# A change to a kernel

A Trainium2 kernel in raw Bass. Each change is traced through the code before it is run; then its result is given, and at the end why.

## The inputs

From the reference program:

~~~python
kernel_name = 'mk_metaformer_d1_conv_nchw384_r4_7182b7'
~~~

The reference program's inputs, by name, type and shape:

~~~text
x: float32 [32, 96, 56, 56]
L0_conv_Wf: float32 [384, 96]
L0_conv_bf: float32 [384]
L0_conv_Wv: float32 [384, 96]
L0_conv_bv: float32 [384]
L0_conv_Wp: float32 [96, 384]
L0_conv_bp: float32 [96]
L0_conv_sim_alpha: float32 [1]
L0_conv_sim_beta: float32 [1]
L0_ffn_W1: float32 [384, 96]
L0_ffn_b1: float32 [384]
L0_ffn_W2: float32 [96, 384]
L0_ffn_b2: float32 [96]
~~~

## The kernel

This version passes the check below. Parts that the changes do not touch are left out, as marked.

~~~python
import numpy as np
import concourse.bass as bass
from concourse import mybir
from contextlib import ExitStack
IMAGES, C, SIDE = 32, 96, 56
PIX = SIDE * SIDE
QS = SIDE // 2
QN = QS * QS
HEADS, HD, CENTERS = 8, 48, 16
D = HEADS * HD
HM = HEADS * CENTERS
ROWS_T = 4
T = QS // ROWS_T
TN = ROWS_T * QS
PW = QS // 4
BN = TN + CENTERS
HALF = PIX // 2
TA = 4
NA, NB = TA * TN, (T - TA) * TN
GROUPS, GSIZE = 5, IMAGES // 5
GQ = GSIZE * 4
XB = 4
BODY = 2 * XB
BODIES = GQ // BODY
F = 4 * C
FC = F // 128
G1, G2 = F // GROUPS, C // GROUPS
HT = QN // 2
BTILES = 6
VN = 2 * C + 2
EPS_C, EPS_T, EPS_Q, QB = 1e-6, 1e-5, 1e-5, 128.0
QCLIP = float(np.float32(QB - EPS_Q))
NORM_FLOOR = 1e-24
START = 16
LOADS = 14
POOL_SETS = 6
DVE_SUMS, DVE_SIGNS, DVE_ALL = 4, 20, 24
CONSTS = {}
def shape_constants():
    parts = {"ident": np.eye(128), "ones": np.ones((128, 128))}
    j, m = np.meshgrid(np.arange(HM), np.arange(HM), indexing="ij")
    same = j // CENTERS == m // CENTERS
    parts["first"] = np.where(same & (j < m), 1.0, 0.0) - np.eye(HM)
    back = np.zeros((128, T, BN))
    back[:, :, 0:TN] = np.eye(128)[:, None, 0:TN]
    for t in range(T):
        for p in range(TN):
# ... lines 48 to 55 left out
    at = 0
    for name, a in parts.items():
        CONSTS[name] = (at, a.shape[1])
        at += a.shape[1]
    return np.concatenate([a.astype(np.float32) for a in parts.values()], 1)
SHAPE_CONSTANTS = shape_constants()
def build(nc, x, Wf, bf, Wv, bv, Wp, bp, alpha, beta, W1, b1, W2, b2, consts, out):
    f32, f16, bf16 = mybir.dt.float32, mybir.dt.float16, mybir.dt.bfloat16
    ALU, ACT, AX = mybir.AluOpType, mybir.ActivationFunctionType, mybir.AxisListType
    MAX = bass.bass_isa.ReduceOp.max
    ctx = ExitStack()
    with ctx:
        def sb(name, shape, dt=f32):
            return ctx.enter_context(nc.sbuf_tensor(name, shape, dt))
        def sem(name):
            return ctx.enter_context(nc.semaphore(name))
        ps = ctx.enter_context(nc.psum_tensor("ps", [128, 8, 512], f32))
        xbuf = sb("xbuf", [C, XB, HALF])
        tok = sb("tok", [C + 2, GQ, 2, QN], f16)
        tq = sb("tq", [C, 2, QN])
        xnT = sb("xnT", [TN, 4, T, C + 1])
# ... lines 77 to 83 left out
        Q = sb("Q", [C + 1, 2, HM])
# ... lines 85 to 96 left out
        hmul = sb("hmul", [HM, 2])
        a1 = sb("a1", [HM, C])
        aggp = sb("aggp", [HM, C])
        nT = sb("nT", [TN, 2, T, C + 2])
        st = {s: sb(f"st_{s}", [TN, 2, T, 6]) for s in "xt"}
        mo = {s: sb(f"mo_{s}", [TN, 2, 10, T]) for s in "xt"}
        hmax = sb("hmax", [128, GQ * 2 * FC])
        ymax = sb("ymax", [C, GQ * 2])
        gam = sb("gam", [128, 2, 2])
        den = sb("den", [128, 2, 2])
        scale = sb("scale", [128, 2])
        turns = sb("turns", [128, 11 * FC * HT // 2])
        cst = sb("cst", [128, SHAPE_CONSTANTS.shape[1]])
        ident16 = sb("ident16", [128, 128], bf16)
        first16 = sb("first16", [HM, HM], bf16)
        halfpow = sb("halfpow", [128, HM])
        wf = sb("wf", [C, 4, C + 1])
        wfT = sb("wfT", [C + 1, D])
        V = sb("V", [C + 1, 4, VN])
# ... lines 116 to 122 left out
        def const(name, rows=128):
            at, n = CONSTS[name]
            return cst[0:rows, at:at + n]
        def bank(b, rows, n, at=0):
            return ps[0:rows, b, at:at + n]
        def pair(b, rows, n):
            return ps[0:rows, b:b + 2, :].rearrange("p b n -> p (b n)")[:, 0:n]
        ident, ones = const("ident"), const("ones")
        backm = const("back", TN).rearrange("p (t n) -> p t n", t=T)
        y32 = tok[:, :, :, :].rearrange("p q s n -> p (q s n)").bitcast(f32).rearrange("p (q n) -> p q n", n=QN)
# ... lines 133 to 139 left out
        def early(rows, *shape):
            n = int(np.prod(shape))
            a = y32.rearrange("p q n -> p (q n)")[0:rows, room[0]:room[0] + n]
            room[0] += n
            names = "abc"[:len(shape)]
            return a.rearrange(f"p ({' '.join(names)}) -> p {' '.join(names)}", **dict(zip(names, shape)))
# ... lines 146 to 149 left out
        NAMES = """x_side x_T x_stats x_sum x_dif x_m2 x_half x_d2 x_v x_var x_rstd x_shift x_norm0 x_norm xn_ps0 xn_ps xn_copied0 xn_copied cen_x cen_f cen_bd
# ... lines 151 to 154 left out
        S = {n: sem("s_" + n) for n in NAMES}
        f_ps, f_sq = sem("f_ps"), sem("f_sq")
        h_ps, h_max = sem("h_ps"), sem("h_max")
        bh_ps, b_gelu, b_high, b_hi, b_mid, b_lo, by_ps, b_y, b_ymax = (
            sem(n) for n in ("bh_ps", "b_gelu", "b_high", "b_hi", "b_mid", "b_lo", "by_ps", "b_y", "b_ymax"))
        STARTED = list(S.values()) + [f_ps, f_sq, h_ps, h_max, bh_ps, b_gelu, b_high, b_hi, b_mid, b_lo, by_ps, b_y, b_ymax]
        x_in = [sem(f"x_in{j}") for j in range(XB)]
        t_out = [sem(f"t_out{j}") for j in range(XB)]
        waited = sem("waited")
        f_in = [sem(f"f_in{i}") for i in range(2)]
        f_out = [sem(f"f_out{i}") for i in range(2)]
        g_max, g_all, g_eps, g_rec, g_scale = (sem(n) for n in ("g_max", "g_all", "g_eps", "g_rec", "g_scale"))
        w_loaded, pe_set, dve_set, pool_set = sem("w_loaded"), sem("pe_set"), sem("dve_set"), sem("pool_set")
        BANKS = ((0, TA, 0, NA, "0"), (TA, T, NA, QN, ""))
        def done(eng, name, q):
            eng.wait_ge(S[name], q + (START + 1))
        X, M, A, R = 3, 2, 1, 0
        FFN, FINAL = "ffn", "final"
        def pipeline(eng, g, part, steps):
            left_out = {"first": FINAL, "middle": None, "last": FFN}[part]
            steps = [s[:3] for s in steps if left_out is None or left_out not in s]
            def slots(js, body, runs):
                for j in js:
                    for phase, lag, step in steps:
                        d = j - lag + phase
                        if runs(j - lag, d):
                            step(d % BODY, g * GQ + body * BODY + d, body * BODY + d, g * BODIES + body + d // BODY)
            if part == "last":
                slots(range(BODY + 1), 0, lambda n, d: n >= 0 and d < BODY)
                return
            slots(range(-X if part == "first" else 0, BODY), 0, lambda n, d: d >= 0 and (n >= 0 or part == "first"))
            with eng.Fori(1, BODIES) as b:
                slots(range(BODY), b, lambda n, d: True)
            slots([BODY], BODIES - 1, lambda n, d: n < BODY)
        def second_pass(eng, g, steps):
            def slots(js, body, runs):
                for j in js:
                    for lag, step in steps:
                        d = j - lag
                        if runs(d):
                            step(d % BTILES, g * (2 * GQ) + body * BTILES + d, body * (BTILES // 2) + d // 2)
            bodies = 2 * GQ // BTILES
            slots(range(BTILES), 0, lambda d: d >= 0)
            with eng.Fori(1, bodies) as b:
                slots(range(BTILES), b, lambda d: True)
            slots(range(BTILES, BTILES + max(lag for lag, _ in steps)), bodies - 1, lambda d: d < BTILES)
        def y_tile(k, place):
            return y32[0:C, bass.ds(place, 1), k % 2 * HT:(k % 2 + 1) * HT].rearrange("c a n -> c (a n)")
        def image_rows(k, lo=0, n=QS):
            v = xbuf[:, k // 2, :].rearrange("c (r w) -> c r w", w=SIDE)
            return v[:, lo:lo + n, k % 2 * QS:(k % 2 + 1) * QS]
        def heads(ap):
            return ap.rearrange("p (h m) -> p h m", m=CENTERS)
        def over_centers(ap):
            return ap.unsqueeze(2).broadcast_to([TN, T * HEADS, CENTERS])
        block = ctx.enter_context(nc.Block())
        @block.sync
        def _(sp):
# ... lines 213 to 232 left out
            def half(a, image, j):
                return a[bass.ds(image + j // 2, 1), j % 2, :, :].rearrange("a c n -> c (a n)")
            def load(src, image, j):
                sp.dma_start(xbuf[:, j, :], half(src, image, j)).then_inc(x_in[j], 16)
            def store(image, j):
                sp.dma_start(half(o_half, image, j), xbuf[:, j, :]).then_inc(t_out[j], 16)
            def load_t(image, j):
                sp.dma_start(fin[:, j % 2, :], half(o_half, image, j)).then_inc(f_in[j % 2], 16)
            def store_final(g, b, j):
                done(sp, "final", g * GQ - GQ + b * BODY + (2 * j + 1))
                sp.dma_start(half(o_half, g * GSIZE - GSIZE + b * (XB // 2), j), fin[:, j % 2, :]).then_inc(f_out[j % 2], 16)
            def final_stored(g, b, j):
                sp.wait_ge(f_out[j % 2], ((g * BODIES + b) * 2 + (j // 2 + 1 - 2 * BODIES)) * 16)
                sp.sem_inc(waited, 1)
# ... lines 247 to 260 left out
            def begin(g):
                sp.wait_ge(by_ps, g * (2 * GQ) + START)
                sp.sem_inc(waited, 1)
                for j in range(2):
                    load_t(g * GSIZE - GSIZE, j)
            def group(g, part):
                with sp.Fori(0, BODIES - 1) as b:
                    body(g, b, part, False)
                body(g, BODIES - 1, part, True)
# ... lines 270 to 288 left out
        def _(pool):
            nc.gpsimd.memset(halfpow[:, :], -0.5).then_inc(pool_set, 1)
            nc.gpsimd.memset(xnT[:, :, :, C:C + 1], 1.0).then_inc(pool_set, 1)
            nc.gpsimd.memset(nT[:, :, :, C:C + 2], 1.0).then_inc(pool_set, 1)
            nc.gpsimd.memset(w1T[:, :], 0.0).then_inc(pool_set, 1)
            nc.gpsimd.memset(w2T[:, :, :], 0.0).then_inc(pool_set, 1)
            nc.gpsimd.memset(gam[:, :, :], 0.0).then_inc(pool_set, 1)
            pool.wait_ge(pool_set, POOL_SETS)
            def met():
                pool.sem_inc(waited, 1)
            def moments(s, eps):
                def step(k, q, place, use):
                    b = k % 2
                    a, w = st[s][:, b, :, :], mo[s][:, b, :, :]
                    done(pool, s + "_stats", q)
                    done(pool, s + "_norm", q - 2)
                    nc.gpsimd.tensor_tensor(w[:, 0, :], a[:, :, 1], a[:, :, 4], ALU.add).then_inc(S[s + "_sum"], 1)
                    nc.gpsimd.tensor_tensor(w[:, 1, :], a[:, :, 1], a[:, :, 4], ALU.subtract).then_inc(S[s + "_dif"], 1)
                    nc.gpsimd.tensor_tensor(w[:, 2, :], a[:, :, 2], a[:, :, 5], ALU.add).then_inc(S[s + "_m2"], 1)
                    done(pool, s + "_sum", q)
                    done(pool, s + "_dif", q)
                    met()
                    nc.gpsimd.tensor_scalar(w[:, 3:5, :], w[:, 0:2, :], -0.5, 0.0, ALU.mult, ALU.add)\
                        .then_inc(S[s + "_half"], 1)
                    done(pool, s + "_m2", q)
                    met()
                    nc.gpsimd.tensor_scalar(w[:, 6, :], w[:, 2, :], 1.0 / C, eps, ALU.mult, ALU.add).then_inc(S[s + "_v"], 1)
                    done(pool, s + "_half", q)
                    nc.gpsimd.tensor_tensor(w[:, 5, :], w[:, 4, :], w[:, 4, :], ALU.mult).then_inc(S[s + "_d2"], 1)
                    done(pool, s + "_d2", q)
                    done(pool, s + "_v", q)
                    nc.gpsimd.tensor_tensor(w[:, 7, :], w[:, 5, :], w[:, 6, :], ALU.add).then_inc(S[s + "_var"], 1)
                    done(pool, s + "_var", q)
                    nc.gpsimd.tensor_tensor(w[:, 8, :], w[:, 7, :], halfpow[0:TN, 0:T], ALU.pow).then_inc(S[s + "_rstd"], 1)
                    done(pool, s + "_rstd", q)
                    nc.gpsimd.tensor_tensor(w[:, 9, :], w[:, 3, :], w[:, 8, :], ALU.mult).then_inc(S[s + "_shift"], 1)
                return step
            def center_squares(k, q, place, use):
                b = k % 2
                done(pool, "cen_bd", q)
                done(pool, "q_ps", q - 2)
                v = cbd[:, b, :, :, :].rearrange("c k h m -> c (k h m)")
                nc.gpsimd.tensor_tensor(csq[:, b, :], v, v, ALU.mult).then_inc(S["cen_sq"], 1)
            def norm_guess(k, q, place, use):
                done(pool, "n2_done", q)
                met()
                nc.gpsimd.tensor_scalar(n2c[:, :], n2[:, :], NORM_FLOOR, 0.0, ALU.max, ALU.add).then_inc(S["n2_floor"], 1)
                done(pool, "n2_floor", q)
                done(pool, "cos_done", q - 1)
                met()
                i32 = mybir.dt.int32
                nc.gpsimd.tensor_scalar(ninv[:, :].bitcast(i32), n2c[:, :].bitcast(i32), -0.5, float(0x5F3759DF),
                                        ALU.mult, ALU.add).then_inc(S["n_newton0"], 1)
            def newton(i):
                def step(k, q, place, use):
                    done(pool, f"n_newton{i}", q)
                    nc.gpsimd.tensor_tensor(ny2[:, :], ninv[:, :], ninv[:, :], ALU.mult).then_inc(S[f"n_square{i}"], 1)
                    done(pool, f"n_square{i}", q)
                    nc.gpsimd.tensor_tensor(nxy[:, :], ny2[:, :], n2c[:, :], ALU.mult).then_inc(S[f"n_part{i}"], 1)
                    done(pool, f"n_part{i}", q)
                    met()
                    nc.gpsimd.tensor_scalar(nxy[:, :], nxy[:, :], -0.5, 1.5, ALU.mult, ALU.add)\
                        .then_inc(S[f"n_factor{i}"], 1)
                    done(pool, f"n_factor{i}", q)
                    nc.gpsimd.tensor_tensor(ninv[:, :], ninv[:, :], nxy[:, :], ALU.mult).then_inc(S[f"n_newton{i + 1}"], 1)
                return step
            def center_norms(k, q, place, use):
                b = k % 2
                done(pool, "cen_n2", q)
                done(pool, "q_done", q - 2)
                nc.gpsimd.tensor_tensor(cinv[:, b:b + 1], cn2[:, b:b + 1], halfpow[0:HM, 0:1], ALU.pow).then_inc(S["cen_inv"], 1)
            def over_partitions(n, i):
                pool.wait_ge(g_max, n)
                met()
                nc.gpsimd.partition_all_reduce(gam[:, i, 1:2], gam[:, i, 0:1], 128, MAX).then_inc(g_all, 1)
            def marks(k, q, place, use):
                done(pool, "top_done", q)
                done(pool, "eqT_ps", q - 1)
                nc.gpsimd.tensor_tensor(heads(eq[:, :]), heads(sig[:, k % 2, :]), over_centers(top[:, :]), ALU.subtract)\
                    .then_inc(S["eq_done"], 1)
            attention = [(X, 1, moments("x", EPS_C)), (M, 1, norm_guess), (M, 1, newton(0)), (M, 1, newton(1)),
                         (M, 1, newton(2)), (X, 1, center_squares), (X, 1, center_norms), (A, 0, marks),
                         (R, 0, moments("t", EPS_T), FFN)]
            def group(g, part):
                pipeline(pool, g, part, attention)
                over_partitions(2 * g + 1, 0)
                def middle_chunk(k, i, place):
                    pool.wait_ge(b_gelu, i + (START + 1))
                    pool.wait_ge(by_ps, i + (START - 2))
                    met()
                    nc.gpsimd.tensor_copy(ghi[:, k % 3, HT:2 * HT], gel[:, k % 3, HT:2 * HT]).then_inc(b_mid, 1)
                second_pass(pool, g, [(0, middle_chunk)])
                over_partitions(2 * g + 2, 1)
            group(0, "first")
            with pool.Fori(1, GROUPS) as g:
                group(g, "middle")
            pipeline(pool, GROUPS, "last", attention)
        @block.scalar
        def _(act):
            def normalise(s, b0, part):
                t0, t1, _, _, end = BANKS[part]
                def step(k, q, place, use):
                    if part == 0:
                        done(act, s + "_shift", q)
                        if s == "x":
                            done(act, "u_ps", q - 4)
                        else:
                            done(act, "n_ps", q - 2)
                    m = mo[s][:, k % 2, :, :]
                    for t in range(t0, t1):
                        dst = xnT[:, k % 4, t, 0:C] if s == "x" else nT[:, k % 2, t, 0:C]
                        ins = nc.scalar.activation(dst, bank(b0 + part, TN, C, (t - t0) * C), ACT.Identity,
                                                   bias=m[:, 9, t:t + 1], scale=m[:, 8, t:t + 1])
                    ins.then_inc(S[s + "_norm" + end], 1)
# ... lines 403 to 409 left out
            def place_t(k, q, place, use):
                done(act, "t_done", q)
                nc.scalar.copy(image_rows(k), tq[:, k % 2, :].rearrange("c (r w) -> c r w", w=QS))\
                    .then_inc(S["t_placed"], 1)
            def copy_x(part):
                _, _, lo, hi, end = BANKS[part]
                def step(k, q, place, use):
                    done(act, "xn_ps" + end, q)
                    if part == 0:
                        done(act, "s_ps", q - 2)
                    n = (hi - lo) // TN
                    src = bank(part, C + 1, n * BN).rearrange("c (t n) -> c t n", n=BN)[:, :, 0:TN]
                    nc.scalar.copy(xn[:, k % 2, lo:hi].rearrange("c (t n) -> c t n", t=n), src)\
                        .then_inc(S["xn_copied" + end], 1)
                return step
            def squares(t0, t1):
                def step(k, q, place, use):
                    if t0 == 0:
                        done(act, "n2_done", q - 1)
                    for t in range(t0, t1):
                        act.wait_ge(f_ps, q * T + (START + t + 1))
                        nc.scalar.activation(sq[:, t, :], bank(2 + t % 2, TN, D), ACT.Square).then_inc(f_sq, 1)
                return step
            def sigmoid(k, q, place, use):
                done(act, "cos_done", q)
                done(act, "sim_done", q - 2)
                nc.scalar.activation(sig[:, k % 2, :], cosb[:, :], ACT.Sigmoid, bias=betac[:, :]).then_inc(S["sig_done"], 1)
            def copy_eq(k, q, place, use):
                done(act, "eqT_ps", q)
                done(act, "first_ps", q - 1)
                nc.scalar.activation(eqT[:, :], ps[:, 4, :].bitcast(bf16)[:, 0:QN], ACT.Relu, bias=ones[0:HM, 0:1],
                                     scale=2.0 ** 127).then_inc(S["eqT_copied"], 1)
            def copy_sim(part):
                _, _, lo, hi, end = BANKS[part]
                def step(k, q, place, use):
                    done(act, "simT_ps" + end, q)
                    if part == 0:
                        done(act, "o_ps", q - 1)
                    nc.scalar.copy(simT[:, lo:hi], bank(4 + part, HM, hi - lo)).then_inc(S["simT_copied" + end], 1)
                return step
            def n_high(half, part):
                _, _, lo, hi, end = BANKS[half]
                def step(k, q, place, use):
                    done(act, "n_ps" + end, q)
                    if part != "first" and half == 0:
                        done(act, "final", q - GQ)
                    o = tok[:, bass.ds(place, 1), 0, lo:hi].rearrange("p a n -> p (a n)")
                    nc.scalar.copy(o, bank(6 + half, C + 2, hi - lo)).then_inc(S["n_hi" + end], 1)
                return step
            def attention(part):
                return [(R, 1, normalise("t", 6, 1), FFN), (A, 1, copy_sim(0)), (R, 1, n_high(0, part), FFN),
                        (A, 1, copy_sim(1)), (R, 1, n_high(1, part), FFN), (X, 1, normalise("x", 0, 0)),
                        (X, 1, normalise("x", 0, 1)), (R, 1, place_t), (X, 1, copy_x(0)), (X, 1, copy_x(1)),
                        (A, 0, sigmoid), (M, 0, squares(0, 2)), (X, 0, gather), (M, 0, squares(2, 5)),
                        (A, 0, copy_eq), (M, 0, squares(5, 7)), (R, 0, normalise("t", 6, 0), FFN)]
            act.wait_ge(w_loaded, 16 * LOADS)
            def group(g, part):
                pipeline(act, g, part, attention(part))
                if part != "first":
                    for i in range(2):
                        act.wait_ge(f_out[i], g * (16 * GSIZE))
                def gelu(k, i, place):
                    act.wait_ge(bh_ps, i + (START + 1))
                    act.wait_ge(b_lo, i + (START - 2))
                    h = 3 * (k % 2)
                    nc.scalar.activation(gel[:, k % 3, :].rearrange("p (c n) -> p c n", c=FC), ps[:, h:h + 3, 0:HT],
                                         ACT.Gelu, scale=scale[:, 0:1]).then_inc(b_gelu, 1)
                    act.wait_ge(by_ps, i + (START - 2))
                    nc.scalar.activation(ghi[:, k % 3, 2 * HT:], ps[:, h + 2, 0:HT], ACT.Gelu, scale=scale[:, 0:1])\
                        .then_inc(b_high, 1)
                def y_out(k, i, place):
                    act.wait_ge(by_ps, i + (START + 1))
                    nc.scalar.activation(y_tile(k, place), bank(6 + k % 2, C, HT), ACT.Identity, bias=b2c[:, :])\
                        .then_inc(b_y, 1)
                act.wait_ge(g_scale, 2 * g + 1)
                second_pass(act, g, [(0, gelu), (3, y_out)])
            group(0, "first")
            with act.Fori(1, GROUPS) as g:
                group(g, "middle")
            pipeline(act, GROUPS, "last", attention("last"))
        @block.vector
        def _(dve):
            count = [0]
            def step(ins):
                count[0] += 1
                ins.then_inc(dve_set, 1)
                dve.wait_ge(dve_set, count[0])
            v = nc.vector
            dve.wait_ge(w_loaded, 16 * LOADS)
            dve.wait_ge(pool_set, POOL_SETS)
            step(v.tensor_copy(ident16[:, :], ident))
            step(v.tensor_copy(first16[:, :], const("first")))
            for w, gt, total, mean, n in ((w1, gt1, wsum1, wmean1, G1 * C), (w2, gt2, wsum2, wmean2, G2 * F)):
                step(v.reduce_sum(total[:, :], w[:, :, :], AX.X))
            assert count[0] == DVE_SUMS
            dve.wait_ge(pe_set, 1)
            step(v.tensor_scalar(wmean1[:, :], bank(0, G1, GROUPS), 1.0 / (G1 * C), None, ALU.mult))
            step(v.tensor_scalar(wmean2[:, :], bank(1, G2, GROUPS), 1.0 / (G2 * F), None, ALU.mult))
            for w, gt, mean, rows, n in ((w1, gt1, wmean1, G1, C), (w2, gt2, wmean2, G2, F)):
                m = mean[:, :].unsqueeze(2).broadcast_to([rows, GROUPS, n])
# ... lines 510 to 530 left out
            assert count[0] == DVE_ALL
            def stats(s, b0):
                def step(k, q, place, use):
                    done(dve, s + "_T", q)
                    done(dve, s + "_rstd", q - 2)
                    for t in range(T):
                        src = bank(b0, TN, C, t * C) if t < TA else bank(b0 + 1, TN, C, (t - TA) * C)
                        last_one = v.bn_stats(st[s][:, k % 2, t, :], src)
                    last_one.then_inc(S[s + "_stats"], 1)
                return step
            def pooled(k, q, place, use):
                done(dve, "xn_copied", q)
                done(dve, "u_done", q - 4)
                sums = pair(0, C + 1, T * BN).rearrange("c (t n) -> c n t", n=BN)[:, TN:BN, :]
                v.reduce_sum(cenx[:, k % 4, :], sums, AX.X).then_inc(S["cen_x"], 1)
            def centers(k, q, place, use):
                done(dve, "cen_f", q)
# ... lines 548 to 553 left out
            def center_floor(k, q, place, use):
                done(dve, "q_ps", q)
                done(dve, "cen_inv", q - 2)
                v.tensor_scalar(cn2[:, k % 2:k % 2 + 1], bank(0, HM, 1, 64), NORM_FLOOR, None, ALU.max)\
                    .then_inc(S["cen_n2"], 1)
            def q_scaled(k, q, place, use):
                done(dve, "cen_inv", q)
                v.tensor_scalar(qT[:, :], bank(0, HM, C + 1, 128), cinv[:, k % 2:k % 2 + 1], alphac[:, :],
                                ALU.mult, ALU.mult).then_inc(S["q_scaled"], 1)
            def q_placed(k, q, place, use):
                done(dve, "q_T", q)
                done(dve, "s_ps", q - 2)
                v.tensor_copy(Q[:, k % 2, :], bank(0, C + 1, HM, 256)).then_inc(S["q_done"], 1)
            def norms(t0, t1):
                def step(k, q, place, use):
                    dve.wait_ge(f_sq, q * T + (START + t1))
                    if t0 == 0:
                        done(dve, "n2_floor", q - 1)
                    ins = v.reduce_sum(n2[:, t0 * HEADS:t1 * HEADS],
                                       sq[:, t0:t1, :].rearrange("p t (h d) -> p (t h) d", d=HD), AX.X)
                    if t1 == T:
                        ins.then_inc(S["n2_done"], 1)
                return step
# ... lines 577 to 582 left out
            def maxima(k, q, place, use):
                done(dve, "sig_done", q)
                v.tensor_reduce(top[:, :], heads(sig[:, k % 2, :]), AX.X, ALU.max).then_inc(S["top_done"], 1)
            def masked(k, q, place, use):
                done(dve, "first_ps", q)
                done(dve, "u_ps", q - 2)
                v.scalar_tensor_tensor(sim[:, k % 2, :], pair(4, TN, T * HM), -1.0, sig[:, k % 2, :],
                                       ALU.is_equal, ALU.mult).then_inc(S["sim_done"], 1)
# ... lines 591 to 596 left out
            def denominators(k, q, place, use):
                done(dve, "a_ps", q)
                v.reciprocal(rden[:, :], bank(5, HM, 1, 2 * C)).then_inc(S["a_rden"], 1)
            def factors(k, q, place, use):
                done(dve, "a_rden", q)
                v.tensor_scalar(hmul[:, :], const("head_of_center"), rden[:, :], None, ALU.mult).then_inc(S["a_mul"], 1)
            def first_heads(k, q, place, use):
                done(dve, "a_mul", q)
                v.tensor_scalar(a1[:, :], bank(5, HM, C), hmul[:, 0:1], None, ALU.mult).then_inc(S["a_half"], 1)
            def second_heads(k, q, place, use):
                done(dve, "a_half", q)
                done(dve, "o_ps", q - 1)
                v.scalar_tensor_tensor(aggp[:, :], bank(5, HM, C, C), hmul[:, 1:2], a1[:, :], ALU.mult, ALU.add)\
                    .then_inc(S["a_done"], 1)
            def residual(half, part):
                _, _, lo, hi, end = BANKS[half]
                def step(k, q, place, use):
                    done(dve, "o_ps" + end, q)
                    if half == 0:
                        done(dve, "t_placed", q - 2)
                        if part != "last":
                            done(dve, "t_T", q - 2)
                    o = bank(4 + half, C, hi - lo).rearrange("c (r w) -> c r w", w=QS)
                    t = tq[:, k % 2, lo:hi].rearrange("c (r w) -> c r w", w=QS)
                    ins = v.scalar_tensor_tensor(t, o, bpc[:, :], image_rows(k, lo // QS, (hi - lo) // QS), ALU.add, ALU.add)
                    if half == 1:
                        ins.then_inc(S["t_done"], 1)
                return step
            def n_low(half):
                _, _, lo, hi, end = BANKS[half]
                def step(k, q, place, use):
                    done(dve, "n_hi" + end, q)
                    high, low = (tok[:, bass.ds(place, 1), i, lo:hi].rearrange("p a n -> p (a n)") for i in range(2))
                    v.tensor_tensor(low, bank(6 + half, C + 2, hi - lo), high, ALU.subtract).then_inc(S["n_lo" + end], 1)
                return step
            def h_largest(u0, u1):
                def step(k, q, place, use):
                    for u in range(u0, u1):
                        dve.wait_ge(h_ps, q * (2 * FC) + (START + u + 1))
                        o = hmax[:, bass.ds(place * (2 * FC) + u, 1)]
                        v.tensor_reduce(o, bank(6 + u % 2, 128, HT), AX.X, ALU.max, apply_absolute_value=True)\
                            .then_inc(h_max, 1)
                return step
            def largest(src, i, rows):
                v.tensor_reduce(gam[0:rows, i, 0:1], src, AX.X, ALU.max).then_inc(g_max, 1)
            def group_scale(n, i):
                dve.wait_ge(g_all, n)
                v.tensor_scalar(den[:, i, 0:1], gam[:, i, 1:2], EPS_Q, None, ALU.add).then_inc(g_eps, 1)
                dve.wait_ge(g_eps, n)
                v.reciprocal(den[:, i, 1:2], den[:, i, 0:1]).then_inc(g_rec, 1)
                dve.wait_ge(g_rec, n)
                v.tensor_scalar(scale[:, i:i + 1], den[:, i, 1:2], QB, None, ALU.mult).then_inc(g_scale, 1)
            def y_of(place):
                return y32[0:C, bass.ds(place, 1), :].rearrange("c a n -> c (a n)")
            def scaled(g, part):
                def step(k, q, place, use):
                    if isinstance(place, int) and place == 0:
                        group_scale(2 * g, 1)
                        dve.wait_ge(g_scale, 2 * g)
                    for d in range(3 * place, 3 * place + 3) if part == "last" else (place,):
                        v.tensor_scalar(y_of(d), y_of(d), scale[0:C, 1:2], QCLIP, ALU.mult, ALU.min)\
                            .then_inc(S["c_min"], 1)
                return step
            def finish(part):
                def one(k, q, place, use):
                    if k % 2 == 0:
                        dve.wait_ge(f_in[k // 2 % 2], use * 32 + (k // 4 + 1 - 2 * BODIES) * 16)
                    done(dve, "c_min", q - GQ)
                    t = fin[:, k // 2 % 2, :].rearrange("c (r w) -> c r w", w=SIDE)[:, :, k % 2 * QS:(k % 2 + 1) * QS]
                    v.scalar_tensor_tensor(t, y_of(place).rearrange("c (r w) -> c r w", w=QS), -QCLIP, t,
                                           ALU.max, ALU.add).then_inc(S["final"], 1)
                def step(k, q, place, use):
                    for d in range(3 * place, 3 * place + 3):
                        one(d % BODY, GROUPS * GQ + d, d, GROUPS * BODIES + d // BODY)
                return step if part == "last" else one
            def attention(g, part):
                return [(M, 1, norms(TA, T)), (R, 1, n_low(0), FFN), (R, 1, n_low(1), FFN), (A, 1, summed),
                         (R, 1, h_largest(0, 2), FFN), (A, 1, denominators), (A, 1, factors), (A, 1, first_heads),
                         (R, 1, h_largest(2, 3), FFN), (A, 1, second_heads), (R, 1, h_largest(3, 5), FFN),
                         (X, 1, pooled), (M, 1, cosine), (X, 1, centers), (A, 1, residual(0, part)),
                         (R, 1, h_largest(5, 6), FFN), (A, 1, residual(1, part)), (X, 1, center_floor),
                         (A, 0, maxima), (X, 1, q_scaled), (R, 0, stats("t", 6), FFN),
                         (R, 0, scaled(g, part), FINAL), (X, 1, q_placed), (M, 0, norms(0, TA)),
                         (X, 0, stats("x", 0)), (A, 0, masked), (R, 0, finish(part), FINAL)]
            def group(g, part):
                pipeline(dve, g, part, attention(g, part))
                dve.wait_ge(h_max, g * (GQ * 2 * FC) + (START + GQ * 2 * FC))
                largest(hmax[:, :], 0, 128)
                group_scale(2 * g + 1, 0)
                def first_chunk(k, i, place):
                    dve.wait_ge(b_gelu, i + (START + 1))
                    dve.wait_ge(by_ps, i + (START - 2))
                    v.tensor_copy(ghi[:, k % 3, 0:HT], gel[:, k % 3, 0:HT]).then_inc(b_hi, 1)
                def low_parts(k, i, place):
                    for high in (b_hi, b_mid, b_high):
                        dve.wait_ge(high, i + (START + 1))
                    dve.wait_ge(by_ps, i + (START - 1))
                    v.scalar_tensor_tensor(glo[:, k % 2, :], gel[:, k % 3, :], QCLIP, ghi[:, k % 3, :],
                                           ALU.min, ALU.subtract).then_inc(b_lo, 1)
                def y_largest(k, i, place):
                    dve.wait_ge(b_y, i + (START + 1))
                    v.tensor_reduce(ymax[:, bass.ds(2 * place + k % 2, 1)], y_tile(k, place), AX.X, ALU.max,
                                    apply_absolute_value=True).then_inc(b_ymax, 1)
                second_pass(dve, g, [(0, first_chunk), (4, y_largest), (1, low_parts)])
                dve.wait_ge(b_ymax, g * (2 * GQ) + (START + 2 * GQ))
                largest(ymax[:, :], 1, C)
                dve.sem_inc(waited, 1)
            group(0, "first")
            with dve.Fori(1, GROUPS) as g:
                group(g, "middle")
            pipeline(dve, GROUPS, "last", attention(GROUPS, "last"))
        @block.tensor
        def _(pe):
            mm, tr = nc.tensor.matmul, nc.tensor.transpose
            pe.wait_ge(w_loaded, 16 * LOADS)
            pe.wait_ge(dve_set, DVE_SUMS)
            mm(bank(0, G1, GROUPS), ones[0:G1, 0:G1], wsum1[:, :], start=True, stop=True)
            mm(bank(1, G2, GROUPS), ones[0:G2, 0:G2], wsum2[:, :], start=True, stop=True)
            for k in range(4):
                tr(bank(2, C + 1, C, k * C), wf[:, k, :], ident[0:C, 0:C])
                ins = tr(bank(3, C, C, k * C), wp[:, k * C:(k + 1) * C], ident[0:C, 0:C])
            ins.then_inc(pe_set, 1)
            pe.wait_ge(dve_set, DVE_SIGNS)
            for k in range(4):
                mm(bank(4 + k // 2, C + 1, 2 * C, k % 2 * 2 * C), wv[:, k, :],
                   wph[:, k, :, :].rearrange("r h o -> r (h o)"), start=True, stop=True)
            for g in range(GROUPS):
                tr(bank(6, C, G1, g * G1), w1[:, g, :], ident[0:G1, 0:G1])
                for c in range(FC):
                    ins = tr(bank(7, 128, G2, c * C + g * G2), w2[:, g, c * 128:(c + 1) * 128], ident[0:G2, 0:G2])
            ins.then_inc(pe_set, 1)
            pe.wait_ge(dve_set, DVE_ALL)
            def tile_bank(b0, rows, n, t):
                return bank(b0, rows, n, t * n) if t < TA else bank(b0 + 1, rows, n, (t - TA) * n)
            def to_tokens(s, b0):
                def step(k, q, place, use):
                    if s == "x":
                        done(pe, "x_side", q)
                        done(pe, "q_done", q - 1)
                    else:
                        done(pe, "t_done", q)
                        pe.wait_ge(h_max, q * (2 * FC) + START)
                    for t in range(T):
                        src = (xq if s == "x" else tq)[:, k % 2, t * TN:(t + 1) * TN]
                        ins = tr(tile_bank(b0, TN, C, t), src, ident[0:C, 0:C])
                    ins.then_inc(S[s + "_T"], 1)
                return step
            def x_back(part):
                t0, t1, _, _, end = BANKS[part]
                def step(k, q, place, use):
                    done(pe, "x_norm" + end, q)
                    for t in range(t0, t1):
                        ins = mm(bank(part, C + 1, BN, (t - t0) * BN), xnT[:, k % 4, t, :], backm[:, t, :], start=True, stop=True)
                    ins.then_inc(S["xn_ps" + end], 1)
                return step
            def centers(k, q, place, use):
                done(pe, "cen_x", q)
                done(pe, "xn_copied", q)
                for c in range(4):
                    ins = mm(bank(0, C, CENTERS, c * CENTERS), wfT[:, c * C:(c + 1) * C], cenx[:, k % 4, :],
                             start=True, stop=True)
                ins.then_inc(S["cen_f"], 1)
            def center_products(k, q, place, use):
                done(pe, "cen_bd", q)
                done(pe, "cen_sq", q)
                mm(bank(0, HM, 1, 64), csq[:, k % 2, :], ones[0:C, 0:1], start=True, stop=True)
                n = 2 * CENTERS
                for c in range(4):
# ... lines 765 to 767 left out
            def q_back(k, q, place, use):
                done(pe, "q_scaled", q)
                tr(bank(0, C + 1, HM, 256), qT[:, :], ident).then_inc(S["q_T"], 1)
            def features(t0, t1):
                def step(k, q, place, use):
                    if t0 == 0:
                        done(pe, "cos_done", q - 1)
                    for t in range(t0, t1):
                        if t in (0, TA):
                            done(pe, "xn_copied0" if t == 0 else "xn_copied", q)
                        if t >= 2:
                            pe.wait_ge(f_sq, q * T + (START + t - 1))
                        mm(bank(2 + t % 2, TN, D), xn[:, k % 2, t * TN:(t + 1) * TN], wfT[:, :], start=True, stop=True)\
                            .then_inc(f_ps, 1)
                return step
# ... lines 783 to 796 left out
            def find_first(k, q, place, use):
                done(pe, "eqT_copied", q)
                for t in range(T):
                    ins = mm(tile_bank(4, TN, HM, t), eqT[:, t * TN:(t + 1) * TN], first16[:, :], start=True, stop=True)
                ins.then_inc(S["first_ps"], 1)
            def sim_back(part):
                t0, t1, _, _, end = BANKS[part]
                def step(k, q, place, use):
                    done(pe, "sim_done", q)
                    for t in range(t0, t1):
                        ins = tr(tile_bank(4, HM, TN, t), sim[:, k % 2, t * HM:(t + 1) * HM], ident[0:TN, 0:TN])
                    ins.then_inc(S["simT_ps" + end], 1)
                return step
# ... lines 810 to 822 left out
            def spread(part):
                _, _, lo, hi, end = BANKS[part]
                def step(k, q, place, use):
                    done(pe, "a_done", q)
                    mm(bank(4 + part, C, hi - lo), aggp[:, :], simT[:, lo:hi], start=True, stop=True)\
                        .then_inc(S["o_ps" + end], 1)
                return step
            def t_back(part):
                t0, t1, _, _, end = BANKS[part]
                def step(k, q, place, use):
                    done(pe, "t_norm" + end, q)
                    for t in range(t0, t1):
                        ins = tr(tile_bank(6, C + 2, TN, t), nT[:, k % 2, t, :], ident[0:TN, 0:TN])
                    ins.then_inc(S["n_ps" + end], 1)
                return step
            def hidden(dst, place, s, c):
                for part in range(2):
                    ins = mm(dst, w1T[:, c * 128:(c + 1) * 128],
                             tok[:, bass.ds(place, 1), part, s * HT:(s + 1) * HT].rearrange("p a n -> p (a n)"),
                             start=part == 0, stop=part == 1)
                return ins
            def hidden_tiles(u0, u1):
                def step(k, q, place, use):
                    for u in range(u0, u1):
                        if u < 2:
                            done(pe, "n_lo0" if u == 0 else "n_lo", q)
                        if u >= 2:
                            pe.wait_ge(h_max, q * (2 * FC) + (START + u - 1))
                        hidden(bank(6 + u % 2, 128, HT), place, u // FC, u % FC).then_inc(h_ps, 1)
                return step
            def attention():
                return [(M, 1, scores), (A, 1, sim_back(0)), (R, 1, t_back(0), FFN), (A, 1, sim_back(1)),
                        (R, 1, t_back(1), FFN), (A, 1, aggregate), (R, 1, hidden_tiles(0, 2), FFN), (A, 1, project),
                        (X, 1, x_back(0)), (R, 1, hidden_tiles(2, 4), FFN), (X, 1, x_back(1)),
                        (R, 1, hidden_tiles(4, 5), FFN), (A, 1, spread(0)), (R, 1, hidden_tiles(5, 6), FFN),
                        (X, 1, centers), (A, 1, spread(1)), (M, 0, features(0, 1)), (X, 1, center_products),
                        (M, 0, features(1, 2)), (R, 0, to_tokens("t", 6), FFN), (M, 0, features(2, 4)),
                        (X, 1, q_back), (M, 0, features(4, 6)), (A, 0, marks_back), (X, 0, to_tokens("x", 0)),
                        (M, 0, features(6, 7)), (A, 0, find_first)]
            def group(g, part):
                pipeline(pe, g, part, attention())
                def up(k, i, place):
                    pe.wait_ge(b_high, i + (START - 1))
                    for c in range(FC):
                        ins = hidden(bank(3 * (k % 2) + c, 128, HT), place, k % 2, c)
                    ins.then_inc(bh_ps, 1)
                def down(k, i, place):
                    pe.wait_ge(b_lo, i + (START + 1))
                    pe.wait_ge(b_y, i + (START - 1))
                    for n, (part, s, c) in enumerate((part, s, c) for part, s in ((ghi, k % 3), (glo, k % 2))
                                                     for c in range(FC)):
                        ins = mm(bank(6 + k % 2, C, HT), w2T[:, c, :], part[:, s, c * HT:(c + 1) * HT],
                                 start=n == 0, stop=n == 2 * FC - 1)
                    ins.then_inc(by_ps, 1)
                done(pe, "q_done", g * GQ + (GQ - 1 + X))
                done(pe, "cos_done", g * GQ + (GQ - 1 + M))
                done(pe, "t_done", g * GQ + (GQ - 1 + A))
                pe.wait_ge(h_max, g * (GQ * 2 * FC) + (START + GQ * 2 * FC))
                second_pass(pe, g, [(0, up), (3, down)])
                pe.wait_ge(b_y, g * (2 * GQ) + (START + 2 * GQ))
            group(0, "first")
            with pe.Fori(1, GROUPS) as g:
                group(g, "middle")
            pipeline(pe, GROUPS, "last", attention())
INPUTS = ["x"] + ["L0_conv_" + n for n in ("Wf", "bf", "Wv", "bv", "Wp", "bp", "sim_alpha", "sim_beta")] \
    + ["L0_ffn_" + n for n in ("W1", "b1", "W2", "b2")]
def kernel(**inputs):
    import concourse.bacc as bacc
    from concourse.bass_utils import run_bass_kernel_spmd
    nc = bacc.Bacc("TRN2", target_bir_lowering=False, num_devices=1)
    arrays = {f"in_{n}": np.ascontiguousarray(inputs[n]) for n in INPUTS}
    arrays["in_constants"] = SHAPE_CONSTANTS
    args = [nc.dram_tensor(n, a.shape, mybir.dt.from_np(a.dtype), kind="ExternalInput").ap() for n, a in arrays.items()]
    args.append(nc.dram_tensor("out_0", (IMAGES, C, SIDE, SIDE), mybir.dt.float32, kind="ExternalOutput").ap())
    build(nc, *args)
    r = run_bass_kernel_spmd(nc, [arrays], core_ids=[0])
    return r.results[0]["out_0"]
~~~

## The check

Each version is built for the chip and then run in the instruction-level simulator with its race detector on. The run must end, and the outputs must be finite and agree with the reference within bounds. A version can fail by a data race, a semaphore race, a deadlock, NaN or inf, wrong values, a read of memory that it has not written, or a refusal by the build. The simulator fills memory that was never written with NaN and refuses most reads of bytes that still belong to an earlier tile. The race detector takes semaphore waits and drains, with what follows from them, as order. Queue order serves between TensorE's matmuls and transposes, except in the row-tile case below; on another engine it does not order a compute instruction's write after an earlier compute instruction's read, whatever the distance. It also counts as data races, when nothing orders them, two engines on one PSUM bank and 32-partition quadrant, reads included; two matmuls from different row tiles of one tiling mode into one bank and quadrant; and two Pool instructions in which different Q7 cores both read or both write the same 16 partitions, the cores being counted from each operand's start partition. A wait on an engine's compute instruction covers its earlier compute instructions. Most reads of SBUF or PSUM bytes last written under another tensor's name are refused, padding included.

## Change 1, to the kernel above

~~~diff
--- before.py
+++ after.py
@@ -62,7 +62,6 @@
 def build(nc, x, Wf, bf, Wv, bv, Wp, bp, alpha, beta, W1, b1, W2, b2, consts, out):
     f32, f16, bf16 = mybir.dt.float32, mybir.dt.float16, mybir.dt.bfloat16
     ALU, ACT, AX = mybir.AluOpType, mybir.ActivationFunctionType, mybir.AxisListType
-    MAX = bass.bass_isa.ReduceOp.max
     ctx = ExitStack()
     with ctx:
         def sb(name, shape, dt=f32):
@@ -103,6 +102,7 @@
         hmax = sb("hmax", [128, GQ * 2 * FC])
         ymax = sb("ymax", [C, GQ * 2])
         gam = sb("gam", [128, 2, 2])
+        ahead = sb("ahead", [128, 1])
         den = sb("den", [128, 2, 2])
         scale = sb("scale", [128, 2])
         turns = sb("turns", [128, 11 * FC * HT // 2])
@@ -163,7 +163,7 @@
         waited = sem("waited")
         f_in = [sem(f"f_in{i}") for i in range(2)]
         f_out = [sem(f"f_out{i}") for i in range(2)]
-        g_max, g_all, g_eps, g_rec, g_scale = (sem(n) for n in ("g_max", "g_all", "g_eps", "g_rec", "g_scale"))
+        g_max, g_T, g_row, g_all, g_eps, g_rec, g_scale = (sem(n) for n in ("g_max", "g_T", "g_row", "g_all", "g_eps", "g_rec", "g_scale"))
         w_loaded, pe_set, dve_set, pool_set = sem("w_loaded"), sem("pe_set"), sem("dve_set"), sem("pool_set")
         BANKS = ((0, TA, 0, NA, "0"), (TA, T, NA, QN, ""))
         def done(eng, name, q):
@@ -357,10 +357,6 @@
                 done(pool, "cen_n2", q)
                 done(pool, "q_done", q - 2)
                 nc.gpsimd.tensor_tensor(cinv[:, b:b + 1], cn2[:, b:b + 1], halfpow[0:HM, 0:1], ALU.pow).then_inc(S["cen_inv"], 1)
-            def over_partitions(n, i):
-                pool.wait_ge(g_max, n)
-                met()
-                nc.gpsimd.partition_all_reduce(gam[:, i, 1:2], gam[:, i, 0:1], 128, MAX).then_inc(g_all, 1)
             def marks(k, q, place, use):
                 done(pool, "top_done", q)
                 done(pool, "eqT_ps", q - 1)
@@ -371,14 +367,12 @@
                          (R, 0, moments("t", EPS_T), FFN)]
             def group(g, part):
                 pipeline(pool, g, part, attention)
-                over_partitions(2 * g + 1, 0)
                 def middle_chunk(k, i, place):
                     pool.wait_ge(b_gelu, i + (START + 1))
                     pool.wait_ge(by_ps, i + (START - 2))
                     met()
                     nc.gpsimd.tensor_copy(ghi[:, k % 3, HT:2 * HT], gel[:, k % 3, HT:2 * HT]).then_inc(b_mid, 1)
                 second_pass(pool, g, [(0, middle_chunk)])
-                over_partitions(2 * g + 2, 1)
             group(0, "first")
             with pool.Fori(1, GROUPS) as g:
                 group(g, "middle")
@@ -478,9 +472,12 @@
                     nc.scalar.activation(ghi[:, k % 3, 2 * HT:], ps[:, h + 2, 0:HT], ACT.Gelu, scale=scale[:, 0:1])\
                         .then_inc(b_high, 1)
                 def y_out(k, i, place):
+                    if isinstance(place, int) and place == GQ - 2 and k % 2 == 1:
+                        nc.scalar.activation(ahead[:, :], ones[:, 0:1], ACT.Sigmoid)
                     act.wait_ge(by_ps, i + (START + 1))
                     nc.scalar.activation(y_tile(k, place), bank(6 + k % 2, C, HT), ACT.Identity, bias=b2c[:, :])\
                         .then_inc(b_y, 1)
+                nc.scalar.activation(ahead[:, :], ones[:, 0:1], ACT.Gelu)
                 act.wait_ge(g_scale, 2 * g + 1)
                 second_pass(act, g, [(0, gelu), (3, y_out)])
             group(0, "first")
@@ -639,20 +636,20 @@
                 return step
             def largest(src, i, rows):
                 v.tensor_reduce(gam[0:rows, i, 0:1], src, AX.X, ALU.max).then_inc(g_max, 1)
+            def largest_of_row(n, i):
+                dve.wait_ge(g_T, n)
+                v.tensor_reduce(gam[0:1, i, 1:2], bank(7, 1, 128), AX.X, ALU.max).then_inc(g_row, 1)
             def group_scale(n, i):
                 dve.wait_ge(g_all, n)
-                v.tensor_scalar(den[:, i, 0:1], gam[:, i, 1:2], EPS_Q, None, ALU.add).then_inc(g_eps, 1)
+                v.tensor_scalar(den[:, i, 0:1], bank(7, 128, 1, 128), EPS_Q, None, ALU.add).then_inc(g_eps, 1)
                 dve.wait_ge(g_eps, n)
                 v.reciprocal(den[:, i, 1:2], den[:, i, 0:1]).then_inc(g_rec, 1)
                 dve.wait_ge(g_rec, n)
                 v.tensor_scalar(scale[:, i:i + 1], den[:, i, 1:2], QB, None, ALU.mult).then_inc(g_scale, 1)
             def y_of(place):
                 return y32[0:C, bass.ds(place, 1), :].rearrange("c a n -> c (a n)")
-            def scaled(g, part):
-                def step(k, q, place, use):
-                    if isinstance(place, int) and place == 0:
-                        group_scale(2 * g, 1)
-                        dve.wait_ge(g_scale, 2 * g)
+            def scaled(part):
+                def step(k, q, place, use):
                     for d in range(3 * place, 3 * place + 3) if part == "last" else (place,):
                         v.tensor_scalar(y_of(d), y_of(d), scale[0:C, 1:2], QCLIP, ALU.mult, ALU.min)\
                             .then_inc(S["c_min"], 1)
@@ -676,12 +673,13 @@
                          (X, 1, pooled), (M, 1, cosine), (X, 1, centers), (A, 1, residual(0, part)),
                          (R, 1, h_largest(5, 6), FFN), (A, 1, residual(1, part)), (X, 1, center_floor),
                          (A, 0, maxima), (X, 1, q_scaled), (R, 0, stats("t", 6), FFN),
-                         (R, 0, scaled(g, part), FINAL), (X, 1, q_placed), (M, 0, norms(0, TA)),
+                         (R, 0, scaled(part), FINAL), (X, 1, q_placed), (M, 0, norms(0, TA)),
                          (X, 0, stats("x", 0)), (A, 0, masked), (R, 0, finish(part), FINAL)]
             def group(g, part):
                 pipeline(dve, g, part, attention(g, part))
                 dve.wait_ge(h_max, g * (GQ * 2 * FC) + (START + GQ * 2 * FC))
                 largest(hmax[:, :], 0, 128)
+                largest_of_row(2 * g + 1, 0)
                 group_scale(2 * g + 1, 0)
                 def first_chunk(k, i, place):
                     dve.wait_ge(b_gelu, i + (START + 1))
@@ -700,6 +698,8 @@
                 second_pass(dve, g, [(0, first_chunk), (4, y_largest), (1, low_parts)])
                 dve.wait_ge(b_ymax, g * (2 * GQ) + (START + 2 * GQ))
                 largest(ymax[:, :], 1, C)
+                largest_of_row(2 * g + 2, 1)
+                group_scale(2 * g + 2, 1)
                 dve.sem_inc(waited, 1)
             group(0, "first")
             with dve.Fori(1, GROUPS) as g:
@@ -728,7 +728,7 @@
             pe.wait_ge(dve_set, DVE_ALL)
             def tile_bank(b0, rows, n, t):
                 return bank(b0, rows, n, t * n) if t < TA else bank(b0 + 1, rows, n, (t - TA) * n)
-            def to_tokens(s, b0):
+            def to_tokens(s, b0, g=0):
                 def step(k, q, place, use):
                     if s == "x":
                         done(pe, "x_side", q)
@@ -736,6 +736,8 @@
                     else:
                         done(pe, "t_done", q)
                         pe.wait_ge(h_max, q * (2 * FC) + START)
+                        if isinstance(place, int) and place == 0 and not (isinstance(g, int) and g == 0):
+                            pe.wait_ge(g_eps, 2 * g)
                     for t in range(T):
                         src = (xq if s == "x" else tq)[:, k % 2, t * TN:(t + 1) * TN]
                         ins = tr(tile_bank(b0, TN, C, t), src, ident[0:C, 0:C])
@@ -850,22 +852,30 @@
                             pe.wait_ge(h_max, q * (2 * FC) + (START + u - 1))
                         hidden(bank(6 + u % 2, 128, HT), place, u // FC, u % FC).then_inc(h_ps, 1)
                 return step
-            def attention():
+            def attention(g):
                 return [(M, 1, scores), (A, 1, sim_back(0)), (R, 1, t_back(0), FFN), (A, 1, sim_back(1)),
                         (R, 1, t_back(1), FFN), (A, 1, aggregate), (R, 1, hidden_tiles(0, 2), FFN), (A, 1, project),
                         (X, 1, x_back(0)), (R, 1, hidden_tiles(2, 4), FFN), (X, 1, x_back(1)),
                         (R, 1, hidden_tiles(4, 5), FFN), (A, 1, spread(0)), (R, 1, hidden_tiles(5, 6), FFN),
                         (X, 1, centers), (A, 1, spread(1)), (M, 0, features(0, 1)), (X, 1, center_products),
-                        (M, 0, features(1, 2)), (R, 0, to_tokens("t", 6), FFN), (M, 0, features(2, 4)),
+                        (M, 0, features(1, 2)), (R, 0, to_tokens("t", 6, g), FFN), (M, 0, features(2, 4)),
                         (X, 1, q_back), (M, 0, features(4, 6)), (A, 0, marks_back), (X, 0, to_tokens("x", 0)),
                         (M, 0, features(6, 7)), (A, 0, find_first)]
+            def column_to_row(n, i):
+                pe.wait_ge(g_max, n)
+                tr(bank(7, 1, 128), gam[:, i, 0:1], ident).then_inc(g_T, 1)
+            def row_to_column(n, i):
+                pe.wait_ge(g_row, n)
+                mm(bank(7, 128, 1, 128), ones[0:1, 0:128], gam[0:1, i, 1:2], start=True, stop=True).then_inc(g_all, 1)
             def group(g, part):
-                pipeline(pe, g, part, attention())
+                pipeline(pe, g, part, attention(g))
                 def up(k, i, place):
                     pe.wait_ge(b_high, i + (START - 1))
                     for c in range(FC):
                         ins = hidden(bank(3 * (k % 2) + c, 128, HT), place, k % 2, c)
                     ins.then_inc(bh_ps, 1)
+                    if isinstance(place, int) and place == 0 and k == 0:
+                        row_to_column(2 * g + 1, 0)
                 def down(k, i, place):
                     pe.wait_ge(b_lo, i + (START + 1))
                     pe.wait_ge(b_y, i + (START - 1))
@@ -878,12 +888,15 @@
                 done(pe, "cos_done", g * GQ + (GQ - 1 + M))
                 done(pe, "t_done", g * GQ + (GQ - 1 + A))
                 pe.wait_ge(h_max, g * (GQ * 2 * FC) + (START + GQ * 2 * FC))
+                column_to_row(2 * g + 1, 0)
                 second_pass(pe, g, [(0, up), (3, down)])
                 pe.wait_ge(b_y, g * (2 * GQ) + (START + 2 * GQ))
+                column_to_row(2 * g + 2, 1)
+                row_to_column(2 * g + 2, 1)
             group(0, "first")
             with pe.Fori(1, GROUPS) as g:
                 group(g, "middle")
-            pipeline(pe, GROUPS, "last", attention())
+            pipeline(pe, GROUPS, "last", attention(GROUPS))
 INPUTS = ["x"] + ["L0_conv_" + n for n in ("Wf", "bf", "Wv", "bv", "Wp", "bp", "sim_alpha", "sim_beta")] \
     + ["L0_ffn_" + n for n in ("W1", "b1", "W2", "b2")]
 def kernel(**inputs):
~~~

### Trace

1. The diff, hunk by hunk.
- `MAX` goes; new SBUF `ahead` [128,1]; new semaphores `g_T`, `g_row`.
- Pool: `over_partitions` and both its calls go.
- ACT: a throwaway Gelu before the `g_scale` wait and a throwaway Sigmoid in `y_out`, both writing `ahead`.
- DVE: `largest_of_row` reads PSUM bank 7 row 0 and writes `gam[0:1,i,1:2]`; `group_scale` reads bank 7 column 128; `scaled` loses `group_scale(2 * g, 1)` and `dve.wait_ge(g_scale, 2 * g)`; `group` now ends with `largest_of_row(2g+2,1)`, `group_scale(2g+2,1)`.
- PE: `to_tokens` gains a `g_eps` wait at place 0; `column_to_row` and `row_to_column` are added, both into bank 7.

2. Constants. IMAGES=32 with GROUPS=5 gives GSIZE=6, so 30 images; the "last" pipeline runs one more BODY of 8 quarters, which is the other 2. GQ=24, BODIES=3, second pass 48 tiles in 8 bodies of 6. The `w1T`/`w2T` zero memsets fit the remainder rows (5·76=380 of 384). Nothing disagrees.

3. New operands. `tr(bank(7, 1, 128), gam[:, i, 0:1], ident)` is a [128,1] fp32 input to a [1,128] fp32 output, 512 bytes in one bank. `mm(bank(7, 128, 1, 128), ones[0:1, 0:128], gam[0:1, i, 1:2])` has K=1, M=128, N=1. Both are SBUF operands starting at partition 0. For i=1 `largest` writes only 96 rows of `gam`; the rest hold the Pool memset, and PE follows it through DVE's `pool_set` wait and `dve_set`. Legal and written.

4. Does bank 7 collide at the hidden-side reduction? PE waits `h_max` for all 24·6 tiles, so DVE's `h_largest` reads are over, then `g_max` 2g+1, then transposes. DVE waits `g_T` before reading row 0. PE runs `up` for k=0 (banks 0..2) and `row_to_column`, which waits `g_row`. DVE waits `g_all`, reads column 128. The next bank 7 writer is `down` with k=1, behind `b_lo`, which needs gelu, which needs `g_scale` 2g+1. Each hand-over has its wait.

5. Could that order deadlock? For g=0, `up` tile 0 needs `b_high` ≥ 15, preset to 16. PE's wait on `g_row`=1 needs DVE's `largest_of_row`, which needs `g_T`=1, already issued by PE. DVE waits `g_all` before its second pass; PE reaches it after the first `up`. ACT waits `g_scale`=1. No cycle. The middle groups give 2g+1 and 2g+2 in step.

6. Bank 7 at the y-side reduction. PE waits `b_y` for all 48, so ACT has finished reading banks 6 and 7. Column, row and scalar read follow the same chain. The next writers of bank 7 are `to_tokens("t",6,g)` at place 0, with `pe.wait_ge(g_eps, 2 * g)`; lag-1 R steps do not run at j=0 for "middle" since n=-1. `g_eps` is the increment of the DVE instruction that reads bank 7. In "last" the FFN steps are dropped, so no writer comes. Covered.

7. `ahead`: two ACT writes with no reader. Gelu, then `b_gelu`/`b_high` from later ACT instructions, then DVE `b_lo`, PE `by_ps`, ACT's earlier `by_ps` waits, then Sigmoid (place 22, d=3, in the drain slots with integer place). Sigmoid to the next Gelu passes through `sim_done` waits that rest on later ACT sigmoids. Ordered.

8. Old contents of `gam` and `den`: `largest` rewrites column 0 after DVE waited `g_T`; row 0 column 1 is rewritten after DVE waited `g_all`; `den` is rewritten after `g_rec`. `scale[:,1:2]` is rewritten after the previous `scaled` reads, which `finish` waits for through `c_min`. Clean.

9. Who now orders the write of `scale[:,1:2]` before its read? The writer is the last line of `group_scale(2g+2,1)` on DVE, incrementing `g_scale` to 2g+2. The removed `dve.wait_ge(g_scale, 2 * g)` was DVE's only wait on that semaphore; the readers are `v.tensor_scalar(y_of(d), y_of(d), scale[0:C, 1:2], ...)`, also DVE. The DVE pipe flush does not make a same-engine read-after-write safe; the Trainium skill (VectorE: DVE Perf Modes) says it needs a semaphore, with a per-partition scalar operand as the measured stale case. The check takes waits and drains as order, with queue order serving on TensorE.

10. Does another wait cover it by a chain? Take group 1, middle, j=0. DVE steps that run before `scaled` at place 0: lag-1 steps drop out (n=-1). `maxima` (A,0) waits `sig_done` for q=25. ACT's sigmoid there waits `cos_done` 25 and `sim_done` 23, both from before the second pass; earlier ACT waits reach only `g_scale` 1 and `by_ps`, not `g_scale` 2. Next, `stats("t",6)` waits `t_T` 24 and `t_rstd` 22. `t_T` comes from PE after `g_eps` ≥ 2, which covers DVE up to the den add only; the reciprocal and the scale write come after it.

11. Could PE have picked up a later DVE instruction before `t_T`? At j=0 PE runs `features(0,1)` and `features(1,2)` first, waiting `cos_done` 25 and `xn_copied` 26, then `to_tokens`. `marks_back`, whose body is left out, is placed after `to_tokens`. The DVE `maxima` increment `top_done` goes to Pool `marks`, and nothing before `t_T` is printed as waiting on it. DVE's own waits on `g_eps` and `g_rec` precede the scale write. The chain stops one instruction pair short.

12. The intervening `maxima` and seven `bn_stats` add distance; the same page's measurement found one intervening DVE op enough on silicon, but that is no wait or drain for the detector. In "last", with `stats("t")` dropped, only `maxima` stands between, so the same hole recurs. At place 1 later waits close it; place 0 is the exposed read.

13. Weighing. Banks, counts, legality and deadlock close on quoted waits. One access does not: `scale[:,1:2]` written and read on DVE with the wait removed, first met at the start of group 1 on every schedule. The forecast is a data race on `scale`; the residual doubt is whether the detector accepts same-engine read-after-write at that distance.

Verdict before the run: it fails with a data race (chance of passing: 16 in 100).

### Result

The version failed with a data race.

~~~text
RaceCondition: Single-core race (core 0)
READ(scale) without proper synchronization with prior op WRITE(scale) which is DVE instruction #1165, but this READ is only synchronized with DVE instructions through #1164.
Prior Instruction I-9957 : DVE TensorScalarPtr wait:S[g_rec]>=2 out=[dt.float32@scale_set+1:[[2, 128], [1, 1]]] in=[dt.float32@den_set+3:[[4, 128], [1, 1]], 128] op0=AluOpType.mult reverse0=False op1=AluOpType.bypass reverse1=False apply_transpose=False is_tensor_scalar_addr=False is_scalar_tensor_tensor=False is_tensor_tensor_scan=False negate_second_output=False  update:S[g_scale]++1
Current Instruction I-9983 : DVE TensorScalarPtr out=[dt.float32@tok_set:[[18816, 96], [1, 784]]] in=[dt.float32@tok_set:[[18816, 96], [1, 784]], dt.float32@scale_set+1:[[2, 96], [1, 1]], 127.99999237060547] op0=AluOpType.mult reverse0=False op1=AluOpType.min reverse1=False apply_transpose=False is_tensor_scalar_addr=False is_scalar_tensor_tensor=False is_tensor_tensor_scan=False negate_second_output=False  update:S[s_c_min]++1
~~~

## Trying a fix

Step 9 names the fault: I-9957, DVE #1165, writes `scale[:, 1:2]` after `g_rec` reaches 2; I-9983 reads it in `scaled`, synchronized only through #1164. One `g_scale` wait after the group's last `group_scale` serves every `scaled`, "last" included.

~~~diff
--- before.py
+++ after.py
@@ -701,4 +701,5 @@
                 largest_of_row(2 * g + 2, 1)
                 group_scale(2 * g + 2, 1)
+                dve.wait_ge(g_scale, 2 * g + 2)
                 dve.sem_inc(waited, 1)
             group(0, "first")
~~~

Each group raises `g_scale` twice, so 2g+2 is exactly the count after its second `group_scale`, and the write completes before any `scaled`. The increment comes from an earlier DVE instruction that waits on nothing later, so no deadlock arises. No space is added. The remaining risk is a fault hidden behind this one, in the bank 7 hand-overs or the `ahead` writes; their quoted waits appear complete. Chance of passing: 86 in 100.

The patched version passed the check.

The run confirms that one `g_scale` wait on DVE closes the race and that it hid no second fault the check can see; the patched version was not run on a chip. The patch cures the fault, since the scale write must now complete before any `scaled` reads it. It also places `maxima` and `stats("t", 6)` of the next group after the scale write, which the fault does not need. The head of `scaled` at place 0 would also serve.

## Why change 1 failed

The rule comes from the check: waits and drains, with what follows from them, count as order, while queue order serves between TensorE's matmuls and transposes, except in the row-tile case, and not between these two DVE compute instructions. Before the change, `dve.wait_ge(g_scale, 2 * g)` stood at place 0 of `scaled`, between the scale write and its first read.

The Trainium skill (VectorE: DVE Perf Modes) reports stale [P,1] scalars on trn2 between consecutive DVE ops. Here `maxima` at least intervenes, and in that measurement one intervening DVE op removed the stale read. That is an observation and not a guarantee of order.

The trace in hindsight. The forecast of the trace was right. Step 9 decided it, and step 10 holds: no other chain reaches the write.

Step 11 is false at "xn_copied 26": `features(0,1)` waits `xn_copied0` for q=26, and `features(1,2)` waits neither name. Its "one instruction pair short" holds for the chain through `t_T` taken alone. DVE's own `g_rec` wait covers the reciprocal as well, so with all waits counted only the scale write is missing, as #1164 against #1165 in the message shows.

Step 5's "preset to 16" rests on left-out lines, though `START` and `STARTED` are printed.

The result settles step 13's doubt: the detector does not accept this same-engine read after write at that distance. The hole in "last" (step 12) was not run by itself; in the patched version the wait at the end of each group covers it too.

To carry over. When a DVE computation is moved earlier and its completion wait is removed from the reader, check that some wait or drain, or what follows from one, still covers the last write of the chain, not only the steps before it; under this check DVE queue order and intervening instructions do not count.
